# A change to a kernel

A Trainium2 kernel in raw Bass. Each change is traced through the code before it is run; then its result is given, and at the end why.

## The inputs

From the reference program:

~~~python
kernel_name = 'mk_gnn_preln_d2_gnn_r8_7e9b3a'
~~~

The reference program's inputs, by name, type and shape:

~~~text
x: float32 [6250, 96]
src: int32 [106250]
dst: int32 [106250]
edge_attr_32: float32 [106250, 32]
L0_gnn_mW1: float32 [128, 96]
L0_gnn_mb1: float32 [96]
L0_gnn_mW2: float32 [96, 96]
L0_gnn_mb2: float32 [96]
L0_gnn_gW1: float32 [128, 96]
L0_gnn_gb1: float32 [96]
L0_gnn_gW2: float32 [96, 1]
L0_gnn_gb2: float32 [1]
L0_gnn_uW1: float32 [192, 96]
L0_gnn_ub1: float32 [96]
L0_gnn_uW2: float32 [96, 96]
L0_gnn_ub2: float32 [96]
L0_gnn_ln_g: float32 [96]
L0_gnn_ln_b: float32 [96]
L1_gnn_W_self1: float32 [96, 96]
L1_gnn_W_neigh1: float32 [96, 96]
L1_gnn_W_pool: float32 [96, 96]
L1_gnn_b_pool: float32 [96]
L1_gnn_W_self2: float32 [96, 96]
L1_gnn_W_neigh2: float32 [96, 96]
L1_gnn_g1: float32 [96]
L1_gnn_beta1: float32 [96]
L1_gnn_g2: float32 [96]
L1_gnn_beta2: float32 [96]
~~~

## The kernel

This version passes the check below. Parts that the changes do not touch are left out, as marked.

~~~python
from contextlib import ExitStack
import concourse.bass as bass
from concourse import mybir
F32 = mybir.dt.float32
I32 = mybir.dt.int32
ALU = mybir.AluOpType
ACT = mybir.ActivationFunctionType
P = 128
N, E, D, DE = 6250, 106250, 96, 32
GROUP = 4
CHUNK = 4 * P
NCH = -(-N // CHUNK)
NPAD = NCH * CHUNK
NT = NPAD // P
LAST = N - (NCH - 1) * CHUNK
ET = -(-E // (P * GROUP)) * GROUP
EPAD = ET * P
NG = ET // GROUP
RING = 4
ROW0 = 2 * D
ROW1 = 2 * D + 1
BN_EPS = LN_EPS = 1e-5
class Step:
    def __init__(self, turn, slot, unroll, count):
        self.turn, self.slot, self.unroll, self.count = turn, slot, unroll, count
    def item(self, lag=0):
        slot, turn = self.slot - lag, self.turn
        while slot < 0:
            slot, turn = slot + self.unroll, turn - 1
        at = turn * self.unroll + slot
        if isinstance(at, int) and not 0 <= at < self.count:
            return None
        return at, slot, turn
# ... lines 34 to 41 left out
def walk_edges(engine, lags, body):
    walk(engine, NG, lags, RING, 2 * RING, body)
def walk_nodes(engine, lags, body):
    walk(engine, NCH, lags, 2, 6, body)
def wait(engine, sem, value):
    if not isinstance(value, int) or value > 0:
        engine.wait_ge(sem, value)
def hold(engine, passed):
    engine.sem_inc(passed, 1)
def gnn(nc, x, src_lanes, dst_lanes, dst_next_lanes, dst_ext, edge_attr_t,
        mW1, mb1, mW2, mb2, gW1, gb1, gW2, gb2, uW1, ub1, uW2, ub2, ln_g, ln_b,
        W_self1, W_neigh1, W_pool, b_pool, W_self2, W_neigh2, g1, beta1, g2, beta2, out):
    with ExitStack() as ctx:
        def sb(name, shape, dt=F32):
            return ctx.enter_context(nc.sbuf_tensor(name, shape, dt))
        def sem(name):
            return ctx.enter_context(nc.semaphore(name))
        def sems(name, n):
            return [sem(f"{name}{i}") for i in range(n)]
# ... lines 61 to 66 stand in the diff
        sum_feat = sb("sum_feat", [D + 1, NPAD])
        max_feat = sb("max_feat", [D, NPAD])
        rows = sb("rows", [P, RING, GROUP * ROW1])
        indices = sb("indices", [P, RING, GROUP], I32)
        stream = sb("stream", [D, RING, GROUP * P])
        pre = sb("pre", [P, 2, GROUP * ROW0])
        gate_act = sb("gate_act", [P, 2, GROUP, D])
        msg = sb("msg", [P, 2, GROUP, D + 1])
        logit = sb("logit", [P, 2, GROUP])
        tanh = sb("tanh", [P, 2, GROUP])
        gate = sb("gate", [P, 2, GROUP])
        onehot = sb("onehot", [P, 2, GROUP, P])
        scanned = sb("scanned", [D, 2, GROUP * P])
        ends = sb("ends", [P, 2, GROUP, D])
        h_tile = sb("h_tile", [P, 2, 4, D])
        h_chunk = sb("h_chunk", [D + 1, 2, CHUNK])
        u_chunk = sb("u_chunk", [D + 1, 2, CHUNK])
        y_tile = sb("y_tile", [P, 2, 4, D])
        out_rows = sb("out_rows", [P, 2, 4 * ROW1])
        mean_chunk, shifted, y_chunk = u_chunk, scanned, h_chunk
        stats = sb("stats", [P, 2, 4, 6])
        mv = sb("mv", [P, 2, 4, 2])
        rstd = sb("rstd", [P, 2, 4])
        nmr = sb("nmr", [P, 2, 4])
# ... lines 91 to 97 stand in the diff
        ident = sb("ident", [P, P])
        columns = sb("columns", [P, P])
        lane = sb("lane", [P, 1])
        ones = sb("ones", [P, P])
# ... lines 102 to 112 left out
        shift_ln = sb("shift_ln", [P, D])
        w_pool = sb("w_pool", [D + 1, D])
        w_self = sb("w_self", [D, 2, D])
        w_neigh = sb("w_neigh", [D, 2, D])
        bn_scale = sb("bn_scale", [D, 2])
        bn_shift = sb("bn_shift", [D, 2])
        bn_stats = sb("bn_stats", [D, 2, NCH, 6])
# ... lines 120 to 124 left out
        ps = ctx.enter_context(nc.psum_tensor("ps", [P, 8, 512], F32))
        edges_loaded = sem("edges_loaded")
# ... lines 127 to 136 stand in the diff
        base_spread = sem("base_spread")
        dst_ready = sem("dst_ready")
        sums_zero = sem("sums_zero")
# ... lines 140 to 145 left out
        a_eps = sem("a_eps")
        a_rstd = sem("a_rstd")
        a_nmr = sem("a_nmr")
        a_h = sem("a_h")
# ... lines 150 to 155 stand in the diff
        attr_loaded = sems("attr_loaded", RING)
        index_loaded = sems("index_loaded", RING)
        gathered = sems("gathered", RING)
# ... lines 159 to 166 left out
        summed = sem("summed")
# ... lines 168 to 176 left out
        c_ln = sem("c_ln")
# ... lines 178 to 184 left out
        c_copied = sem("c_copied")
        c_kept = sem("c_kept")
        c_pool = sem("c_pool")
        c_evac = sem("c_evac")
        c_stored = sems("c_stored", 2)
        mask_loaded = sems("mask_loaded", RING)
        index1_loaded = sems("index1_loaded", RING)
        gathered1 = sems("gathered1", RING)
# ... lines 193 to 195 left out
        onehot1_done = sem("onehot1_done")
        turned_back = sem("turned_back")
# ... lines 198 to 206 stand in the diff
        e_kept = sem("e_kept")
        e_bn = sem("e_bn")
# ... lines 209 to 214 left out
        f_stored = sems("f_stored", 2)
        block = ctx.enter_context(nc.Block())
# ... lines 217 to 238 stand in the diff
                    wait(sp, a_evac, at + 1)
# ... lines 240 to 253 stand in the diff
                    at, slot, turn = c
                    wait(sp, c_evac, at + 1)
                    sp.dma_start(tile_rows(table1)[:, bass.ds(at * 4, 4), :],
                                 out_rows[:, slot, :].rearrange("p (t f) -> p t f", f=ROW1))\
                      .then_inc(c_stored[slot], 16)
            walk_nodes(sp, 4, store1)
            sp.wait_ge(same_stored, 16)
            sp.wait_ge(pre_product, NG)
            for slot in range(RING):
# ... lines 263 to 276 stand in the diff
                    wait(sp, f_added, at + 1)
                    sp.dma_start(out[:, bass.ds(at * 4, 4), :], y_tile[:, slot, :, :]).then_inc(f_stored[slot], 16)
            walk_nodes(sp, 3, store_out)
            sp.wait_ge(f_stored[0], 16 * ((NCH + 1) // 2))
            sp.wait_ge(f_stored[1], 16 * (NCH // 2))
        @block.gpsimd
        def _(pool):
            nc.gpsimd.memset(power[:, :], -0.5).then_inc(consts_made, 1)
            nc.gpsimd.memset(ident[:, :], 0.0).then_inc(consts_made, 1)
            nc.gpsimd.memset(ones[:, :], 1.0).then_inc(consts_made, 1)
            pool.wait_ge(consts_made, 3)
            nc.gpsimd.affine_select(out=ident[:, :], in_=ident[:, :], compare_op=ALU.not_equal, fill=1.0,
                                    base=0, pattern=[[-1, P]], channel_multiplier=1).then_inc(consts_made, 1)
            nc.gpsimd.iota(columns[:, :], [[1, P]], 0, 0, allow_small_or_imprecise_dtypes=True)\
              .then_inc(columns_made, 1)
# ... lines 292 to 305 stand in the diff
                    wait(pool, a_stats, at + 1)
                    wait(pool, a_rstd, at)
                    hold(pool, pool_passed)
                    nc.gpsimd.tensor_scalar(var_eps[:, :], mv[:, slot, :, 1], LN_EPS, None, ALU.add)\
# ... lines 310 to 313 left out
                    nc.gpsimd.tensor_tensor(rstd[:, slot, :], var_eps[:, :], power[:, :], ALU.pow)\
                      .then_inc(a_rstd, 1)
# ... lines 316 to 329 stand in the diff
                wait(pool, pre_added, at - RING + 1)
                hold(pool, pool_passed)
                for j in range(GROUP):
                    nc.gpsimd.indirect_dma_start(
                        rows[:, slot, j * ROW0:(j + 1) * ROW0], None, table0[:, :],
                        bass.IndirectOffsetOnAxis(ap=indices[:, slot, j:j + 1], axis=0)).then_inc(gathered[slot], 16)
            walk_edges(pool, 0, gather0)
            def update(step):
                if (c := step.item(1)):
# ... lines 339 to 341 left out
                    hold(pool, pool_passed)
                    nc.gpsimd.tensor_scalar(var_eps[:, :], mv[:, slot, :, 1], LN_EPS, None, ALU.add)\
# ... lines 344 to 348 left out
                if (c := step.item(2)):
# ... lines 350 to 352 left out
                    hold(pool, pool_passed)
                    nc.gpsimd.tensor_scalar(var_eps2[:, :], mv[:, slot, :, 1], LN_EPS, None, ALU.add)\
                      .then_inc(c_eps2, 1)
# ... lines 356 to 367 stand in the diff
                at, slot, turn = step.item()
                wait(pool, index1_loaded[slot], (turn + 1) * 16)
                wait(pool, picked, at - RING + 1)
                hold(pool, pool_passed)
                for j in range(GROUP):
                    nc.gpsimd.indirect_dma_start(
                        rows[:, slot, j * ROW1:(j + 1) * ROW1], None, table1[:, :],
                        bass.IndirectOffsetOnAxis(ap=indices[:, slot, j:j + 1], axis=0)).then_inc(gathered1[slot], 16)
            walk_edges(pool, 0, gather1)
            pool.wait_ge(e_bn, 2)
            nc.gpsimd.tensor_scalar(bn_c[:, 0:2], bn_mv[:, :, 1], BN_EPS, None, ALU.add).then_inc(e_pow, 1)
# ... lines 379 to 381 left out
        def _(act):
            def load(to, of):
                act.dma_start(to, of).then_inc(weights_loaded, 16)
# ... lines 385 to 394 left out
            load(w_gate[:, :], gW2.rearrange("n a -> (n a)").partition_broadcast(P))
            load(b_gate[:, :], gb2.partition_broadcast(P))
# ... lines 397 to 403 left out
            load(scale_ln[:, :], ln_g.partition_broadcast(P))
            load(shift_ln[:, :], ln_b.partition_broadcast(P))
            load(w_pool[0:D, :], W_pool)
            load(w_pool[D:D + 1, :], row(b_pool))
            for k, (s, n, g, b) in enumerate(((W_self1, W_neigh1, g1, beta1), (W_self2, W_neigh2, g2, beta2))):
                load(w_self[:, k, :], s)
                load(w_neigh[:, k, :], n)
                load(bn_scale[:, k:k + 1], col(g))
            act.dma_start(bn_shift[:, 0:1], col(beta1)).then_inc(weights_loaded, 16)
            act.dma_start(bn_shift[:, 1:2], col(beta2)).then_inc(weights_loaded, 16)
            def prepare(step):
                if (c := step.item(1)):
# ... lines 416 to 418 left out
                    wait(act, a_kept, 2 * (at - 1))
                    for j in range(4):
                        last = nc.scalar.activation(h_tile[:, slot, j, :], x_nodes[:, bass.ds(at * 4 + j, 1), :]
# ... lines 422 to 424 left out
                if (c := step.item(3)):
# ... lines 426 to 428 left out
                    nc.scalar.activation(pre[:, slot, :].rearrange("p (b f) -> p b f", b=2),
                                         ps[:, 2 + 2 * slot:4 + 2 * slot, 0:2 * ROW0], ACT.Copy).then_inc(a_evac, 1)
            walk_nodes(act, 3, prepare)
            act.wait_ge(a_stored[0], 16 * ((NCH + 1) // 2))
            act.wait_ge(a_stored[1], 16 * (NCH // 2))
            def edges0(step):
# ... lines 435 to 440 left out
                if (c := step.item(0)):
                    at, slot, turn = c
                    z = pre[:, slot % 2, :].rearrange("p (t k f) -> p t k f", t=GROUP, k=2)
                    wait(act, pre_added, at + 1)
                    wait(act, logits_done, at - 1)
                    nc.scalar.activation(gate_act[:, slot % 2, :, :], z[:, :, 1, :], ACT.Gelu).then_inc(gate_gelu, 1)
                    wait(act, summed, at - 1)
# ... lines 448 to 454 stand in the diff
                    wait(act, c_nmr, at + 1)
                    wait(act, c_stored[slot], turn * 16)
                    for j in range(4):
                        last = nc.scalar.activation(out_rows[:, slot, j * ROW1:j * ROW1 + D],
                                                    x_nodes[:, bass.ds(at * 4 + j, 1), :]
# ... lines 460 to 462 left out
                if (c := step.item(0)):
# ... lines 464 to 466 left out
                    nc.scalar.activation(u_chunk[0:D, slot, :], ps[0:D, slot, :], ACT.Gelu).then_inc(c_gelu, 1)
                if (c := step.item(4)):
                    at, slot, turn = c
                    wait(act, c_pool, at + 1)
                    nc.scalar.activation(out_rows[:, slot, :].rearrange("p (t f) -> p t f", f=ROW1)[:, :, D + 1:ROW1],
                                         ps[:, 6 + slot, 0:4 * D].rearrange("p (t f) -> p t f", f=D), ACT.Relu)\
                      .then_inc(c_evac, 1)
            walk_nodes(act, 4, update)
            def edges1(step):
                if (c := step.item(1)):
# ... lines 477 to 479 left out
                    for j in range(GROUP):
                        last = nc.scalar.activation(ends[:, slot % 2, j, :], ps[:, 2 + slot % 2, j * D:(j + 1) * D],
                                                    ACT.Copy, scale=is_end[:, bass.ds(at * GROUP + j, 1)])
                    last.then_inc(ends_done, 1)
            walk_edges(act, 1, edges1)
            def outs(step):
                if (c := step.item(2)):
                    at, slot, turn = c
                    wait(act, e_out, at + 1)
                    nc.scalar.activation(sum_feat[0:D, bass.ds(at * CHUNK, CHUNK)], ps[0:D, 2 + slot, :], ACT.Copy)
                    nc.scalar.activation(max_feat[:, bass.ds(at * CHUNK, CHUNK)], ps[0:D, 4 + slot, :], ACT.Copy)\
                      .then_inc(e_kept, 1)
            walk_nodes(act, 2, outs)
            act.wait_ge(e_bn, 8)
            def finish(step):
                if (c := step.item(0)):
                    at, slot, turn = c
                    wait(act, f_leaky, at - 1)
                    nc.scalar.activation(shifted[:, slot, :], sum_feat[0:D, bass.ds(at * CHUNK, CHUNK)], ACT.Identity,
                                         bias=bn_c[:, 2:3], scale=bn_a[:, 0:1]).then_inc(f_shift, 1)
            walk_nodes(act, 0, finish)
# ... lines 501 to 514 stand in the diff
                    wait(pe, a_h, at + 1)
                    wait(pe, a_copied, at - 1)
                    for j in range(4):
                        last = nc.tensor.transpose(ps[0:D, slot, j * P:(j + 1) * P], h_tile[:, slot, j, :], ident[:, :])
                    last.then_inc(a_turned, 1)
                if (c := step.item(2)):
                    at, slot, turn = c
                    wait(pe, a_copied, at + 1)
                    wait(pe, a_evac, at - 1)
                    for j in range(4):
                        last = nc.tensor.matmul(ps[:, 2 + 2 * slot + j // 2, (j % 2) * ROW0:(j % 2 + 1) * ROW0],
                                                h_chunk[:, slot, j * P:(j + 1) * P], w_table0[:, :],
# ... lines 527 to 532 stand in the diff
            nc.tensor.matmul(ps[0:D + 1, 7, 0:D], w_m2t[:, :], w_u1_agg[:, :], start=True, stop=True)\
              .then_inc(u1_product, 1)
            pe.wait_ge(a_evac, NCH)
            pe.wait_ge(a_copied, NCH)
            def edges0(step):
                if (c := step.item(0)):
# ... lines 539 to 541 left out
                    for j in range(GROUP):
                        last = nc.tensor.matmul(
# ... lines 544 to 550 stand in the diff
                    wait(pe, window_added, 4 * (at - 1))
                    for j in range(GROUP):
# ... lines 553 to 563 stand in the diff
                    wait(pe, c_gelu, at - 1)
                    nc.tensor.matmul(ps[0:D, slot, :], w_u1_h[:, :], h_feat[:, bass.ds(at * CHUNK, CHUNK)],
                                     start=True, stop=False)
                    nc.tensor.matmul(ps[0:D, slot, :], w_u1_sum[:, :], sum_feat[:, bass.ds(at * CHUNK, CHUNK)],
                                     start=False, stop=True).then_inc(c_u, 1)
                if (c := step.item(1)):
# ... lines 570 to 572 left out
                    for j in range(4):
                        last = nc.tensor.matmul(ps[:, 2 + slot, j * D:(j + 1) * D], u_chunk[:, slot, j * P:(j + 1) * P],
                                                w_u2[:, :], start=True, stop=True)
                    last.then_inc(c_update, 1)
                if (c := step.item(3)):
                    at, slot, turn = c
                    wait(pe, c_h, at + 1)
                    wait(pe, c_copied, at - 1)
                    for j in range(4):
                        last = nc.tensor.transpose(ps[0:D, 4 + slot, j * P:(j + 1) * P],
                                                   out_rows[:, slot, j * ROW1:j * ROW1 + D], ident[:, :])
                    last.then_inc(c_turned, 1)
                if (c := step.item(4)):
                    at, slot, turn = c
                    wait(pe, c_copied, at + 1)
                    wait(pe, c_evac, at - 1)
                    for j in range(4):
                        last = nc.tensor.matmul(ps[:, 6 + slot, j * D:(j + 1) * D], h_chunk[:, slot, j * P:(j + 1) * P],
                                                w_pool[:, :], start=True, stop=True)
                    last.then_inc(c_pool, 1)
            walk_nodes(pe, 4, update)
            pe.wait_ge(c_evac, NCH)
            pe.wait_ge(c_copied, NCH)
            pe.wait_ge(c_hs, NCH)
            def edges1(step):
                if (c := step.item(0)):
                    at, slot, turn = c
                    wait(pe, gathered1[slot], (turn + 1) * 64)
                    wait(pe, scan_done, at - 1)
                    for j in range(GROUP):
                        last = nc.tensor.transpose(ps[0:D, slot % 2, j * P:(j + 1) * P],
                                                   rows[:, slot, j * ROW1 + D + 1:(j + 1) * ROW1], ident[:, :])
                    last.then_inc(turned, 1)
                if (c := step.item(1)):
# ... lines 607 to 609 left out
                    for j in range(GROUP):
                        last = nc.tensor.transpose(ps[:, 2 + slot % 2, j * D:(j + 1) * D],
                                                   scanned[:, slot % 2, j * P:(j + 1) * P], ident[0:D, 0:D])
                    last.then_inc(turned_back, 1)
                if (c := step.item(2)):
# ... lines 615 to 617 left out
                    wait(pe, window1_added, 8 * (at - 1))
                    for j in range(GROUP):
                        nc.tensor.matmul(ps[0:D + 1, 4 + slot % 2, j * P:(j + 1) * P],
                                         rows[:, slot, j * ROW1:j * ROW1 + D + 1],
                                         onehot[:, slot % 2, j, :], start=True, stop=True)
                        last = nc.tensor.matmul(ps[0:D, 6 + slot % 2, j * P:(j + 1) * P], ends[:, slot % 2, j, :],
                                                onehot[:, slot % 2, j, :], start=True, stop=True)
                    last.then_inc(picked, 1)
            walk_edges(pe, 2, edges1)
# ... lines 627 to 649 stand in the diff
                    wait(pe, f_leaky, at + 1)
                    wait(pe, f_added, at - 1)
                    for j in range(4):
                        last = nc.tensor.transpose(ps[:, 6 + slot, j * D:(j + 1) * D],
                                                   y_chunk[0:D, slot, j * P:(j + 1) * P], ident[0:D, 0:D])
                    last.then_inc(f_turned, 1)
# ... lines 656 to 676 stand in the diff
                    nc.vector.bn_stats(stats[:, slot, j, :], of(j)).then_inc(done[0], 1)
                wait(dve, done[0], done[1])
                hold(dve, dve_passed)
# ... lines 680 to 682 left out
            def minus_mean_rstd(slot, done):
                nc.vector.scalar_tensor_tensor(out=nmr[:, slot, :], in0=mv[:, slot, :, 0], scalar=-1.0,
# ... lines 685 to 695 stand in the diff
                    wait(dve, a_rstd, at + 1)
                    wait(dve, a_h, at - 1)
                    minus_mean_rstd(slot, a_nmr)
                if (c := step.item(2)):
# ... lines 700 to 715 stand in the diff
                    dst_i[0:1, bass.ds(at * GROUP, GROUP)], engines=[mybir.EngineType.DVE], min_val=0, max_val=N,
                    skip_runtime_bounds_check_because="destinations are node numbers, the padding's is N")[1]
            def edges0(step):
                if (c := step.item(1)):
# ... lines 720 to 722 left out
                    for j in range(GROUP):
                        last = nc.vector.tensor_tensor_reduce(
                            out=gate_act[:, slot % 2, j, :], in0=gate_act[:, slot % 2, j, :], in1=w_gate[:, :],
                            scale=1.0, scalar=0.0, op0=ALU.mult, op1=ALU.add, accum_out=logit[:, slot % 2, j:j + 1])
                    last.then_inc(logits_done, 1)
                if (c := step.item(0)):
                    at, slot, turn = c
                    wait(dve, gathered[slot], (turn + 1) * 64)
                    wait(dve, pre_product, at + 1)
                    wait(dve, msg_gelu, at - 1)
                    nc.vector.tensor_tensor(pre[:, slot % 2, :].rearrange("p (b f) -> p b f", b=2),
# ... lines 734 to 749 stand in the diff
                    if one:
                        at, slot, turn = one
                        last = nc.vector.tensor_scalar(onehot[:, slot % 2, j, :], columns[:, :],
                                                       dst_rel[:, bass.ds(at * GROUP + j, 1)],
# ... lines 754 to 766 stand in the diff
                    wait(dve, c_rstd2, at + 1)
                    wait(dve, c_h, at - 1)
                    minus_mean_rstd(slot, c_nmr)
                if (c := step.item(1)):
                    at, slot, turn = c
                    wait(dve, c_update, at + 1)
                    nc.vector.tensor_tensor(h_tile[:, slot, :, :], ps[:, 2 + slot, 0:4 * D]
                                            .rearrange("p (t f) -> p t f", f=D),
                                            h_nodes[:, bass.ds(at * 4, 4), :], ALU.add).then_inc(c_hs, 1)
                    wait(dve, c_hs, at + 1)
                    moments(lambda j: h_tile[:, slot, j, :], slot, (c_bn, 4 * at + 4), c_stats)
                if (c := step.item(2)):
                    at, slot, turn = c
                    wait(dve, c_rstd, at + 1)
                    for j in range(4):
                        last = nc.vector.tensor_scalar(y_tile[:, slot, j, :], h_tile[:, slot, j, :],
                                                       mv[:, slot, j, 0:1], rstd[:, slot, j:j + 1],
# ... lines 784 to 806 stand in the diff
            dve.wait_ge(sums_cleared, 1)
            def edges1(step):
                if (c := step.item(0)):
# ... lines 810 to 813 left out
                    nc.vector.tensor_tensor_scan(scanned[:, slot % 2, :], stream[:, slot, :], ps[0:D, slot % 2, :],
                                                 0.0, ALU.mult, ALU.max).then_inc(scan_done, 1)
                one, three = step.item(1), step.item(3)
                if one:
                    wait(dve, picked, one[0] - 1)
                if three:
                    wait(dve, picked, three[0] + 1)
                    base = bases(three[0])
                for j in range(GROUP):
                    if one:
                        at, slot, turn = one
                        last = nc.vector.tensor_scalar(onehot[:, slot % 2, j, :], columns[:, :],
                                                       dst_rel[:, bass.ds(at * GROUP + j, 1)], None, ALU.is_equal)
                        if j == GROUP - 1:
                            last.then_inc(onehot1_done, 1)
                    if three:
                        at, slot, turn = three
                        window = sum_feat[:, bass.ds(base[j], P)]
                        wait(dve, window1_added, (at * GROUP + j) * 2)
                        nc.vector.tensor_tensor(window, window, ps[0:D + 1, 4 + slot % 2, j * P:(j + 1) * P], ALU.add)\
                          .then_inc(window1_added, 1)
                        window = max_feat[:, bass.ds(base[j], P)]
# ... lines 836 to 855 stand in the diff
                    hold(dve, dve_passed)
                    width = LAST if isinstance(at, int) and at == NCH - 1 else CHUNK
                    for k, kept in enumerate((sum_feat, max_feat)):
                        nc.vector.bn_stats(bn_stats[:, k, bass.ds(at, 1), :].rearrange("p a f -> p (a f)"),
                                           kept[0:D, bass.ds(at * CHUNK, width)]).then_inc(e_stats, 1)
            walk_nodes(dve, 2, outs)
            dve.wait_ge(e_stats, 2 * NCH)
# ... lines 863 to 866 left out
            nc.vector.tensor_tensor(bn_a[:, :], bn_scale[:, :], bn_rstd[:, :], ALU.mult).then_inc(e_bn, 1)
            dve.wait_ge(e_bn, 3)
            nc.vector.tensor_tensor(bn_am[:, :], bn_a[:, :], bn_mv[:, :, 0], ALU.mult).then_inc(e_bn, 1)
            dve.wait_ge(e_bn, 4)
            nc.vector.tensor_tensor(bn_am[:, :], bn_shift[:, :], bn_am[:, :], ALU.subtract).then_inc(e_bn, 1)
            dve.wait_ge(e_bn, 5)
            nc.vector.tensor_tensor(bn_c[:, 2:3], bn_am[:, 0:1], bn_am[:, 1:2], ALU.add).then_inc(e_bn, 3)
            dve.wait_ge(e_kept, NCH)
            def finish(step):
                if (c := step.item(0)):
                    at, slot, turn = c
                    wait(dve, f_shift, at + 1)
                    nc.vector.scalar_tensor_tensor(out=shifted[:, slot, :],
                                                   in0=max_feat[:, bass.ds(at * CHUNK, CHUNK)], scalar=bn_a[:, 1:2],
                                                   in1=shifted[:, slot, :], op0=ALU.mult, op1=ALU.add)\
                      .then_inc(f_sum, 1)
                if (c := step.item(1)):
# ... lines 884 to 886 left out
                    nc.vector.scalar_tensor_tensor(out=y_chunk[0:D, slot, :], in0=shifted[:, slot, :], scalar=0.01,
                                                   in1=shifted[:, slot, :], op0=ALU.mult, op1=ALU.max)\
                      .then_inc(f_leaky, 1)
                if (c := step.item(2)):
# ... lines 891 to 893 left out
                    nc.vector.tensor_tensor(y_tile[:, slot, :, :],
                                            ps[:, 6 + slot, 0:4 * D].rearrange("p (t f) -> p t f", f=D),
                                            x_nodes[:, bass.ds(at * 4, 4), :], ALU.add).then_inc(f_added, 1)
# ... lines 897 to 930 left out
~~~

## The check

Each version is built for the chip and then run in the instruction-level simulator with its race detector on. The run must end, and the outputs must be finite and agree with the reference within bounds. A version can fail by a data race, a semaphore race, a deadlock, NaN or inf, wrong values, a read of memory that it has not written, or a refusal by the build. The simulator fills memory that was never written with NaN and refuses most reads of bytes that still belong to an earlier tile.

## Change 1, to the kernel above

~~~diff
--- before.py
+++ after.py
@@ -61,6 +61,7 @@
         table0 = nc.dram_tensor("table0", (NPAD, ROW0), F32)
         table1 = nc.dram_tensor("table1", (NPAD, ROW1), F32)
         same_dst = nc.dram_tensor("same_dst", (EPAD,), F32)
+        inv_degree = nc.dram_tensor("inv_degree", (NPAD,), F32)
         x_nodes = sb("x_nodes", [P, NT, D])
         h_nodes = sb("h_nodes", [P, NT, D])
         h_feat = sb("h_feat", [D + 1, NPAD])
@@ -91,7 +92,7 @@
         var_eps = sb("var_eps", [P, 4])
         var_eps2 = sb("var_eps2", [P, 4])
         power = sb("power", [P, 4])
-        degree = sb("degree", [D + 1, 2, CHUNK])
+        degree = sb("degree", [P, NT])
         dst_i = sb("dst_i", [P, ET], I32)
         dst_rel = sb("dst_rel", [P, ET])
         is_end = sb("is_end", [P, ET])
@@ -127,10 +128,11 @@
         pool_passed = sem("pool_passed")
         dve_passed = sem("dve_passed")
         weights_loaded = sem("weights_loaded")
-        x_loaded = sem("x_loaded")
+        x_loaded = sems("x_loaded", 3)
         consts_made = sem("consts_made")
         columns_made = sem("columns_made")
         cleared = sem("cleared")
+        biases_made = sem("biases_made")
         same_made = sem("same_made")
         same_stored = sem("same_stored")
         dst_float = sem("dst_float")
@@ -150,6 +152,7 @@
         a_turned = sem("a_turned")
         a_copied = sem("a_copied")
         a_kept = sem("a_kept")
+        a_shifted = sem("a_shifted")
         a_product = sem("a_product")
         a_evac = sem("a_evac")
         a_stored = sems("a_stored", 2)
@@ -198,9 +201,10 @@
         ends_done = sem("ends_done")
         picked = sem("picked")
         window1_added = sem("window1_added")
-        e_degree = sem("e_degree")
-        e_recip = sem("e_recip")
-        e_spread = sem("e_spread")
+        degree_moved = sem("degree_moved")
+        degree_inverted = sem("degree_inverted")
+        inverse_stored = sem("inverse_stored")
+        inverse_loaded = sems("inverse_loaded", 2)
         e_mean = sem("e_mean")
         e_out = sem("e_out")
         e_stats = sem("e_stats")
@@ -217,22 +221,22 @@
         staging = rows[:, :, :].rearrange("p a b -> p (a b)").bitcast(I32)
         row_dst = staging[:, 0:ET]
         row_prev = staging[:, ET:2 * ET]
-        next_i = staging[:, 2 * ET:3 * ET]
+        next_i = is_end[:, :].bitcast(I32)
         same = onehot[:, :, :, :].rearrange("p a b c -> p (a b c)")[:, 0:ET]
         N_EDGE_LOADS, N_WEIGHT_LOADS = 4, 27
+        X_PIECES = ((0, 1), (1, 4), (4, NCH))
         def rows0(slot):
             return rows[:, slot, 0:GROUP * ROW0]
         def tile_rows(t):
             return t.rearrange("(t p) f -> p t f", p=P)
         @block.sync
         def _(sp):
-            sp.dma_start(dst_i[:, :], dst_lanes).then_inc(edges_loaded, 16)
+            for k, (a, b) in enumerate(X_PIECES):
+                sp.dma_start(x_nodes[:, a * 4:b * 4, :], x[:, a * 4:b * 4, :]).then_inc(x_loaded[k], 16)
             sp.dma_start(row_dst, dst_ext[1:EPAD + 1].rearrange("(p t) -> p t", p=P)).then_inc(edges_loaded, 16)
             sp.dma_start(row_prev, dst_ext[0:EPAD].rearrange("(p t) -> p t", p=P)).then_inc(edges_loaded, 16)
+            sp.dma_start(dst_i[:, :], dst_lanes).then_inc(edges_loaded, 16)
             sp.dma_start(next_i, dst_next_lanes).then_inc(edges_loaded, 16)
-            sp.dma_start(x_nodes[:, :, :], x).then_inc(x_loaded, 16)
-            sp.wait_ge(same_made, 1)
-            sp.dma_start(same_dst.rearrange("(p t) -> p t", p=P), same).then_inc(same_stored, 16)
             def store0(step):
                 if (c := step.item(3)):
                     at, slot, turn = c
@@ -240,14 +244,16 @@
                     sp.dma_start(tile_rows(table0)[:, bass.ds(at * 4, 4), :],
                                  pre[:, slot, :].rearrange("p (t f) -> p t f", f=ROW0)).then_inc(a_stored[slot], 16)
             walk_nodes(sp, 3, store0)
+            sp.wait_ge(same_made, 1)
+            sp.dma_start(same_dst.rearrange("(p t) -> p t", p=P), same).then_inc(same_stored, 16)
             def load0(step):
                 at, slot, turn = step.item()
+                wait(sp, gathered[slot], turn * 64)
+                sp.dma_start(indices[:, slot, :], src_lanes[:, bass.ds(at * GROUP, GROUP)])\
+                  .then_inc(index_loaded[slot], 16)
                 wait(sp, pre_product, at - RING + 1)
                 sp.dma_start(stream[0:DE, slot, :], edge_attr_t[:, bass.ds(at * CHUNK, CHUNK)])\
                   .then_inc(attr_loaded[slot], 16)
-                wait(sp, gathered[slot], turn * 64)
-                sp.dma_start(indices[:, slot, :], src_lanes[:, bass.ds(at * GROUP, GROUP)])\
-                  .then_inc(index_loaded[slot], 16)
             walk_edges(sp, 0, load0)
             def store1(step):
                 if (c := step.item(4)):
@@ -263,14 +269,26 @@
                 sp.wait_ge(gathered[slot], 64 * (NG // RING))
             def load1(step):
                 at, slot, turn = step.item()
+                wait(sp, gathered1[slot], turn * 64)
+                sp.dma_start(indices[:, slot, :], src_lanes[:, bass.ds(at * GROUP, GROUP)])\
+                  .then_inc(index1_loaded[slot], 16)
                 wait(sp, scan_done, at - RING + 1)
                 sp.dma_start(stream[:, slot, :],
                              same_dst[bass.ds(at * CHUNK, CHUNK)].partition_broadcast(D))\
                   .then_inc(mask_loaded[slot], 16)
-                wait(sp, gathered1[slot], turn * 64)
-                sp.dma_start(indices[:, slot, :], src_lanes[:, bass.ds(at * GROUP, GROUP)])\
-                  .then_inc(index1_loaded[slot], 16)
             walk_edges(sp, 0, load1)
+            sp.wait_ge(window1_added, 2 * ET)
+            sp.dma_start(degree[:, :], sum_feat[D:D + 1, :].rearrange("a (p t) -> a p t", p=P)).then_inc(degree_moved, 16)
+            sp.wait_ge(degree_inverted, 2)
+            sp.dma_start(inv_degree.rearrange("(p t) -> p t", p=P), degree[:, :]).then_inc(inverse_stored, 16)
+            sp.wait_ge(inverse_stored, 16)
+            def load_inverse(step):
+                at, slot, turn = step.item()
+                wait(sp, e_mean, at - 1)
+                sp.dma_start(stream[:, slot, :],
+                             inv_degree[bass.ds(at * CHUNK, CHUNK)].partition_broadcast(D))\
+                  .then_inc(inverse_loaded[slot], 16)
+            walk_nodes(sp, 0, load_inverse)
             def store_out(step):
                 if (c := step.item(3)):
                     at, slot, turn = c
@@ -292,14 +310,6 @@
             nc.gpsimd.iota(lane[:, :], [[0, 1]], 0, 1, allow_small_or_imprecise_dtypes=True)\
               .then_inc(columns_made, 1)
             pool.wait_ge(columns_made, 2)
-            nc.gpsimd.memset(h_chunk[D:D + 1, :, :], 1.0).then_inc(cleared, 1)
-            nc.gpsimd.memset(h_feat[D:D + 1, :], 1.0).then_inc(cleared, 1)
-            nc.gpsimd.memset(u_chunk[D:D + 1, :, :], 1.0).then_inc(cleared, 1)
-            pool.wait_ge(cleared, 3)
-            nc.gpsimd.memset(max_feat[:, :], 0.0).then_inc(cleared, 1)
-            pool.wait_ge(cleared, 4)
-            for j in range(GROUP):
-                nc.gpsimd.memset(out_rows[:, :, j * ROW1 + D:j * ROW1 + D + 1], 1.0).then_inc(cleared, 1)
             def prepare(step):
                 if (c := step.item(0)):
                     at, slot, turn = c
@@ -316,14 +326,18 @@
                 if (c := step.item(2)):
                     at, slot, turn = c
                     wait(pool, a_h, at + 1)
-                    nc.gpsimd.tensor_copy(h_nodes[:, bass.ds(at * 4, 4), :], h_tile[:, slot, :, :]).then_inc(a_kept, 1)
-                    wait(pool, a_copied, at + 1)
-                    nc.gpsimd.tensor_copy(h_feat[0:D, bass.ds(at * CHUNK, CHUNK)], h_chunk[0:D, slot, :])\
-                      .then_inc(a_kept, 1)
+                    if isinstance(at, int) and at == 0:
+                        pool.wait_ge(weights_loaded, 16 * N_WEIGHT_LOADS)
+                    hold(pool, pool_passed)
+                    chunk = x_nodes[:, bass.ds(at * 4, 4), :]
+                    nc.gpsimd.tensor_tensor(chunk, chunk, shift_ln[:, :].unsqueeze(1).to_broadcast([P, 4, D]), ALU.add)\
+                      .then_inc(a_shifted, 1)
             walk_nodes(pool, 2, prepare)
+            pool.wait_ge(a_shifted, NCH)
+            nc.gpsimd.memset(h_feat[D:D + 1, :], 1.0).then_inc(biases_made, 1)
             pool.wait_ge(a_stored[0], 16 * ((NCH + 1) // 2))
             pool.wait_ge(a_stored[1], 16 * (NCH // 2))
-            pool.wait_ge(dst_ready, 3)
+            pool.wait_ge(same_made, 1)
             def gather0(step):
                 at, slot, turn = step.item()
                 wait(pool, index_loaded[slot], (turn + 1) * 16)
@@ -356,12 +370,7 @@
                     wait(pool, c_eps2, at + 1)
                     nc.gpsimd.tensor_tensor(rstd[:, slot, :], var_eps2[:, :], power[:, :], ALU.pow)\
                       .then_inc(c_rstd2, 1)
-                if (c := step.item(4)):
-                    at, slot, turn = c
-                    wait(pool, c_copied, at + 1)
-                    nc.gpsimd.tensor_copy(h_feat[0:D, bass.ds(at * CHUNK, CHUNK)], h_chunk[0:D, slot, :])\
-                      .then_inc(c_kept, 1)
-            walk_nodes(pool, 4, update)
+            walk_nodes(pool, 2, update)
             pool.wait_ge(c_stored[0], 16 * ((NCH + 1) // 2))
             pool.wait_ge(c_stored[1], 16 * (NCH // 2))
             def gather1(step):
@@ -448,7 +457,7 @@
                     nc.scalar.activation(msg[:, slot % 2, :, 0:D], z[:, :, 0, :], ACT.Gelu).then_inc(msg_gelu, 1)
             act.wait_ge(u1_ready, 1)
             walk_edges(act, 1, edges0)
-            act.wait_ge(cleared, 8)
+            act.wait_ge(sums_zero, 7)
             def update(step):
                 if (c := step.item(3)):
                     at, slot, turn = c
@@ -501,14 +510,8 @@
         @block.tensor
         def _(pe):
             pe.wait_ge(consts_made, 4)
-            pe.wait_ge(dst_float, 1)
-            half = ET // 2
-            for k in range(2):
-                last = nc.tensor.matmul(ps[:, 6 + k, 0:half], ones[0:1, :], dst_rel[0:1, k * half:(k + 1) * half],
-                                        start=True, stop=True)
-            last.then_inc(base_spread, 1)
             pe.wait_ge(weights_loaded, 16 * N_WEIGHT_LOADS)
-            pe.wait_ge(cleared, 1)
+            pe.wait_ge(cleared, 2)
             def prepare(step):
                 if (c := step.item(1)):
                     at, slot, turn = c
@@ -527,6 +530,12 @@
                                                 start=True, stop=True)
                     last.then_inc(a_product, 1)
             walk_nodes(pe, 2, prepare)
+            pe.wait_ge(dst_float, 1)
+            half = ET // 2
+            for k in range(2):
+                last = nc.tensor.matmul(ps[:, 6 + k, 0:half], ones[0:1, :], dst_rel[0:1, k * half:(k + 1) * half],
+                                        start=True, stop=True)
+            last.then_inc(base_spread, 1)
             pe.wait_ge(dst_ready, 3)
             nc.tensor.transpose(ps[0:D, 6, 0:D], w_m2[:, :], ident[0:D, 0:D]).then_inc(m2_turned, 1)
             pe.wait_ge(m2_copied, 1)
@@ -544,7 +553,7 @@
                             ps[:, 2 * (slot % 2) + j // 2, (j % 2) * ROW0:(j % 2 + 1) * ROW0],
                             stream[0:DE, slot, j * P:(j + 1) * P], w_edge[:, :], start=True, stop=True)
                     last.then_inc(pre_product, 1)
-                if (c := step.item(1)):
+                if (c := step.item(2)):
                     at, slot, turn = c
                     wait(pe, msg_gelu, at + 1)
                     wait(pe, onehot_done, at + 1)
@@ -553,11 +562,11 @@
                         last = nc.tensor.matmul(ps[0:D + 1, 4 + slot % 2, j * P:(j + 1) * P], msg[:, slot % 2, j, :],
                                                 onehot[:, slot % 2, j, :], start=True, stop=True)
                     last.then_inc(summed, 1)
-            walk_edges(pe, 1, edges0)
+            walk_edges(pe, 2, edges0)
             pe.wait_ge(window_added, ET)
             pe.wait_ge(u1_ready, 2)
             pe.wait_ge(a_kept, 2 * NCH)
-            pe.wait_ge(cleared, 8)
+            pe.wait_ge(biases_made, 1)
             def update(step):
                 if (c := step.item(0)):
                     at, slot, turn = c
@@ -627,23 +636,17 @@
             pe.wait_ge(window1_added, 2 * ET)
             pe.wait_ge(c_kept, NCH)
             def outs(step):
-                if (c := step.item(0)):
-                    at, slot, turn = c
-                    wait(pe, e_recip, at + 1)
-                    wait(pe, e_mean, at - 1)
-                    nc.tensor.matmul(ps[0:D, slot, :], ones[D:D + 1, 0:D], degree[D:D + 1, slot, :],
-                                     start=True, stop=True).then_inc(e_spread, 1)
-                if (c := step.item(1)):
-                    at, slot, turn = c
-                    wait(pe, e_mean, at + 1)
-                    wait(pe, e_kept, at - 1)
-                    for k, near in enumerate((mean_chunk[0:D, slot, :], max_feat[:, bass.ds(at * CHUNK, CHUNK)])):
-                        nc.tensor.matmul(ps[0:D, 2 + 2 * k + slot, :], w_self[:, k, :],
-                                         h_feat[0:D, bass.ds(at * CHUNK, CHUNK)], start=True, stop=False)
-                        last = nc.tensor.matmul(ps[0:D, 2 + 2 * k + slot, :], w_neigh[:, k, :], near,
-                                                start=False, stop=True)
-                    last.then_inc(e_out, 1)
-            walk_nodes(pe, 1, outs)
+                at, slot, turn = step.item()
+                h = h_feat[0:D, bass.ds(at * CHUNK, CHUNK)]
+                wait(pe, e_kept, at - 1)
+                nc.tensor.matmul(ps[0:D, 4 + slot, :], w_self[:, 1, :], h, start=True, stop=False)
+                nc.tensor.matmul(ps[0:D, 4 + slot, :], w_neigh[:, 1, :], max_feat[:, bass.ds(at * CHUNK, CHUNK)],
+                                 start=False, stop=True)
+                nc.tensor.matmul(ps[0:D, 2 + slot, :], w_self[:, 0, :], h, start=True, stop=False)
+                wait(pe, e_mean, at + 1)
+                nc.tensor.matmul(ps[0:D, 2 + slot, :], w_neigh[:, 0, :], mean_chunk[0:D, slot, :],
+                                 start=False, stop=True).then_inc(e_out, 1)
+            walk_nodes(pe, 0, outs)
             def finish(step):
                 if (c := step.item(2)):
                     at, slot, turn = c
@@ -656,21 +659,9 @@
             walk_nodes(pe, 2, finish)
         @block.vector
         def _(dve):
-            dve.wait_ge(edges_loaded, 16 * N_EDGE_LOADS)
-            nc.vector.tensor_copy(dst_rel[:, :], dst_i[:, :]).then_inc(dst_float, 1)
-            nc.vector.tensor_tensor(same, row_dst, row_prev, ALU.is_equal).then_inc(same_made, 1)
-            nc.vector.tensor_tensor(is_end[:, :], dst_i[:, :], next_i, ALU.not_equal).then_inc(dst_float, 1)
-            dve.wait_ge(columns_made, 2)
-            nc.vector.tensor_scalar(lane[:, :], lane[:, :], float(P - 1), None, ALU.is_ge).then_inc(dst_float, 1)
-            dve.wait_ge(dst_float, 3)
-            nc.vector.tensor_scalar(is_end[:, :], is_end[:, :], lane[:, 0:1], None, ALU.max).then_inc(dst_ready, 1)
-            dve.wait_ge(base_spread, 1)
-            half = ET // 2
-            for k in range(2):
-                nc.vector.tensor_tensor(dst_rel[:, k * half:(k + 1) * half], dst_rel[:, k * half:(k + 1) * half],
-                                        ps[:, 6 + k, 0:half], ALU.subtract).then_inc(dst_ready, 1)
+            nc.vector.memset(h_chunk[D:D + 1, :, :], 1.0).then_inc(cleared, 1)
+            nc.vector.memset(u_chunk[D:D + 1, :, :], 1.0).then_inc(cleared, 1)
             nc.vector.memset(msg[:, :, :, D:D + 1], 1.0).then_inc(sums_zero, 1)
-            nc.vector.memset(sum_feat[:, :], 0.0).then_inc(sums_zero, 1)
             def moments(of, slot, done, ready):
                 hold(dve, dve_passed)
                 for j in range(4):
@@ -685,11 +676,14 @@
                                                in1=rstd[:, slot, :], op0=ALU.mult, op1=ALU.mult).then_inc(done, 1)
             def node_tile(t, at, j):
                 return t[:, bass.ds(at * 4 + j, 1), :].rearrange("p a f -> p (a f)")
-            dve.wait_ge(x_loaded, 16)
             def prepare(step):
                 if (c := step.item(0)):
                     at, slot, turn = c
                     wait(dve, a_nmr, at - 1)
+                    if isinstance(at, int):
+                        for k, (first, _) in enumerate(X_PIECES):
+                            if at == first:
+                                dve.wait_ge(x_loaded[k], 16)
                     moments(lambda j: node_tile(x_nodes, at, j), slot, (a_bn, 4 * at + 4), a_stats)
                 if (c := step.item(1)):
                     at, slot, turn = c
@@ -700,16 +694,36 @@
                     at, slot, turn = c
                     wait(dve, a_turned, at + 1)
                     wait(dve, a_product, at - 1)
-                    wait(dve, a_kept, 2 * (at - 1))
                     nc.vector.tensor_copy(h_chunk[0:D, slot, :], ps[0:D, slot, :]).then_inc(a_copied, 1)
+                    nc.vector.tensor_copy(h_nodes[:, bass.ds(at * 4, 4), :], h_tile[:, slot, :, :]).then_inc(a_kept, 1)
+                    wait(dve, a_copied, at + 1)
+                    nc.vector.tensor_copy(h_feat[0:D, bass.ds(at * CHUNK, CHUNK)], h_chunk[0:D, slot, :])\
+                      .then_inc(a_kept, 1)
             walk_nodes(dve, 2, prepare)
+            dve.wait_ge(edges_loaded, 16 * N_EDGE_LOADS)
+            nc.vector.tensor_tensor(same, row_dst, row_prev, ALU.is_equal).then_inc(same_made, 1)
+            nc.vector.tensor_copy(dst_rel[:, :], dst_i[:, :]).then_inc(dst_float, 1)
+            nc.vector.tensor_tensor(is_end[:, :], dst_i[:, :], next_i, ALU.not_equal).then_inc(dst_float, 1)
+            dve.wait_ge(columns_made, 2)
+            nc.vector.tensor_scalar(lane[:, :], lane[:, :], float(P - 1), None, ALU.is_ge).then_inc(dst_float, 1)
+            dve.wait_ge(dst_float, 3)
+            nc.vector.tensor_scalar(is_end[:, :], is_end[:, :], lane[:, 0:1], None, ALU.max).then_inc(dst_ready, 1)
+            dve.wait_ge(base_spread, 1)
+            half = ET // 2
+            for k in range(2):
+                nc.vector.tensor_tensor(dst_rel[:, k * half:(k + 1) * half], dst_rel[:, k * half:(k + 1) * half],
+                                        ps[:, 6 + k, 0:half], ALU.subtract).then_inc(dst_ready, 1)
+            nc.vector.memset(sum_feat[:, :], 0.0).then_inc(sums_zero, 1)
+            nc.vector.memset(max_feat[:, :], 0.0).then_inc(sums_zero, 1)
+            for j in range(GROUP):
+                nc.vector.memset(out_rows[:, :, j * ROW1 + D:j * ROW1 + D + 1], 1.0).then_inc(sums_zero, 1)
             dve.wait_ge(weights_loaded, 16 * N_WEIGHT_LOADS)
             dve.wait_ge(m2_turned, 1)
             nc.vector.tensor_copy(w_m2t[:, 0:D], ps[0:D, 6, 0:D]).then_inc(m2_copied, 1)
             nc.vector.tensor_scalar(b_gate[:, :], b_gate[:, :], 0.5, None, ALU.mult).then_inc(u1_ready, 1)
             dve.wait_ge(u1_product, 1)
             nc.vector.tensor_copy(w_u1_sum[:, :], ps[0:D + 1, 7, 0:D]).then_inc(u1_ready, 1)
-            dve.wait_ge(sums_zero, 2)
+            dve.wait_ge(sums_zero, 7)
             dve.wait_ge(same_stored, 16)
             def bases(at):
                 return nc.values_load_multi_w_load_instructions(
@@ -734,16 +748,16 @@
                                             rows0(slot).rearrange("p (b f) -> p b f", b=2),
                                             ps[:, 2 * (slot % 2):2 * (slot % 2) + 2, 0:2 * ROW0], ALU.add)\
                       .then_inc(pre_added, 1)
-                one, two = step.item(1), step.item(2)
+                one, three = step.item(1), step.item(3)
                 if one:
                     at, slot, turn = one
                     wait(dve, tanh_done, at + 1)
                     wait(dve, summed, at - 1)
                     nc.vector.tensor_scalar(gate[:, slot % 2, :], tanh[:, slot % 2, :], 0.5, 0.5, ALU.mult, ALU.add)\
                       .then_inc(gate_done, 1)
-                if two:
-                    wait(dve, summed, two[0] + 1)
-                    base = bases(two[0])
+                if three:
+                    wait(dve, summed, three[0] + 1)
+                    base = bases(three[0])
                 if one:
                     wait(dve, gate_done, one[0] + 1)
                 for j in range(GROUP):
@@ -754,13 +768,13 @@
                                                        gate[:, slot % 2, j:j + 1], ALU.is_equal, ALU.mult)
                         if j == GROUP - 1:
                             last.then_inc(onehot_done, 1)
-                    if two:
-                        at, slot, turn = two
+                    if three:
+                        at, slot, turn = three
                         window = sum_feat[:, bass.ds(base[j], P)]
                         wait(dve, window_added, at * GROUP + j)
                         nc.vector.tensor_tensor(window, window, ps[0:D + 1, 4 + slot % 2, j * P:(j + 1) * P], ALU.add)\
                           .then_inc(window_added, 1)
-            walk_edges(dve, 2, edges0)
+            walk_edges(dve, 3, edges0)
             def update(step):
                 if (c := step.item(3)):
                     at, slot, turn = c
@@ -784,23 +798,23 @@
                                                        ALU.subtract, ALU.mult)
                     last.then_inc(c_ln, 1)
                     y, chunk = y_tile[:, slot, :, :], x_nodes[:, bass.ds(at * 4, 4), :]
-                    wait(dve, c_ln, 4 * at + 1)
+                    wait(dve, c_ln, 3 * at + 1)
                     nc.vector.tensor_tensor(y, y, scale_ln[:, :].unsqueeze(1).to_broadcast([P, 4, D]), ALU.mult)\
                       .then_inc(c_ln, 1)
-                    wait(dve, c_ln, 4 * at + 2)
-                    nc.vector.tensor_tensor(y, y, shift_ln[:, :].unsqueeze(1).to_broadcast([P, 4, D]), ALU.add)\
-                      .then_inc(c_ln, 1)
-                    wait(dve, c_ln, 4 * at + 3)
+                    wait(dve, c_ln, 3 * at + 2)
                     nc.vector.tensor_tensor(chunk, chunk, y, ALU.add).then_inc(c_ln, 1)
-                    wait(dve, c_ln, 4 * at + 4)
+                    wait(dve, c_ln, 3 * at + 3)
                     moments(lambda j: node_tile(x_nodes, at, j), slot, (c_bn2, 4 * at + 4), c_stats2)
                 if (c := step.item(3)):
                     at, slot, turn = c
                     wait(dve, c_turned, at + 1)
                     wait(dve, c_pool, at - 1)
-                    wait(dve, c_kept, at - 1)
                     nc.vector.tensor_copy(h_chunk[0:D, slot, :], ps[0:D, 4 + slot, :]).then_inc(c_copied, 1)
+                    wait(dve, c_copied, at + 1)
+                    nc.vector.tensor_copy(h_feat[0:D, bass.ds(at * CHUNK, CHUNK)], h_chunk[0:D, slot, :])\
+                      .then_inc(c_kept, 1)
             dve.wait_ge(a_kept, 2 * NCH)
+            dve.wait_ge(a_shifted, NCH)
             walk_nodes(dve, 3, update)
             dve.wait_ge(c_u, NCH)
             nc.vector.memset(sum_feat[:, :], 0.0).then_inc(sums_cleared, 1)
@@ -836,20 +850,17 @@
                         nc.vector.tensor_tensor(window, window, ps[0:D, 6 + slot % 2, j * P:(j + 1) * P], ALU.max)\
                           .then_inc(window1_added, 1)
             walk_edges(dve, 3, edges1)
+            dve.wait_ge(degree_moved, 16)
+            nc.vector.tensor_scalar(degree[:, :], degree[:, :], 1.0, None, ALU.max).then_inc(degree_inverted, 1)
+            dve.wait_ge(degree_inverted, 1)
+            nc.vector.reciprocal(degree[:, :], degree[:, :]).then_inc(degree_inverted, 1)
             def outs(step):
                 if (c := step.item(0)):
                     at, slot, turn = c
-                    wait(dve, e_spread, at - 1)
-                    nc.vector.tensor_scalar(degree[D:D + 1, slot, :], sum_feat[D:D + 1, bass.ds(at * CHUNK, CHUNK)],
-                                            1.0, None, ALU.max).then_inc(e_degree, 1)
-                    wait(dve, e_degree, at + 1)
-                    nc.vector.reciprocal(degree[D:D + 1, slot, :], degree[D:D + 1, slot, :]).then_inc(e_recip, 1)
-                if (c := step.item(1)):
-                    at, slot, turn = c
-                    wait(dve, e_spread, at + 1)
+                    wait(dve, inverse_loaded[slot], (turn + 1) * 16)
                     wait(dve, e_out, at - 1)
                     nc.vector.tensor_tensor(mean_chunk[0:D, slot, :], sum_feat[0:D, bass.ds(at * CHUNK, CHUNK)],
-                                            ps[0:D, slot, :], ALU.mult).then_inc(e_mean, 1)
+                                            stream[:, slot, :], ALU.mult).then_inc(e_mean, 1)
                 if (c := step.item(2)):
                     at, slot, turn = c
                     wait(dve, e_kept, at + 1)
~~~

### Trace

1. Hunks in order.
- DRAM `inv_degree` is added. `degree` goes from [97, 2, 512] to [128, 52].
- Semaphores: `x_loaded` becomes three; `biases_made`, `a_shifted`, `degree_*` and `inverse_*` replace `e_degree`, `e_recip`, `e_spread`.
- `next_i` moves from `rows` to `is_end`.
- SP: x loads come first in three pieces, the `same` store follows `store0`, `load0` and `load1` load indices first, and a degree round trip plus `load_inverse` is added.
- Pool: memsets leave, `h_feat`/`h_nodes` copies leave, `shift_ln` is added into `x_nodes`, and gather0 waits `same_made`.
- ACT waits `sums_zero` 7 instead of `cleared` 8.
- PE: `base_spread` follows prepare, the edges0 sum has lag 2, and `outs` is rewritten.
- DVE: edge preparation follows prepare, memsets and copies arrive, edges0 has lag 3, `c_ln` counts 3 per chunk, and `outs` is rewritten.

2. Constants: NCH = 13, NPAD = 6656, NT = 52, ET = 832, NG = 208, half = 416. 6656 = 128*52, so `degree` holds one value per padded node. Its bytes per partition fall from 4096 to 208, so space is no question.

3. x pieces. Chunks 0, 1-3 and 4-12 are loaded under `x_loaded[0..2]`. DVE waits at 0, 1 and 4 only where `at` is a Python int. Does `at == 4` occur as an int? The body of `walk` is left out. Its call is `walk(engine, NCH, lags, 2, 6, body)`, and a lag of 4 with `at - 1` needs five static steps, which fits 6 as the static head. Step 4 is then inside it. Other engines reach x through `a_stats` or `a_nmr`. This rests partly on an unseen line.

4. Is `next_i` in `is_end` safe? The DMA fills it, and DVE waits `edges_loaded` 64 (four DMAs, full total). The `not_equal` then reads and writes the same 4-byte elements at the same addresses, and `dst_float` 3 precedes the next use. `row_dst` and `row_prev` take 1664 of 3088 elements of `rows`. They are read by the instruction that raises `same_made`, which gather0 awaits. Closed.

5. Store of `same`: SP finishes `store0`, then waits `same_made`. DVE raises that after its prepare, which needs nothing later from SP. DVE waits `same_stored` 16 before edges0 overwrites `onehot`. No cycle.

6. Prepare, middle trip s. DVE item 2 (chunk s-2) copies `h_chunk`, `h_nodes`, then waits `a_copied` and copies `h_feat`. The dropped `wait(dve, a_kept, 2 * (at - 1))` guarded Pool's reads; the reader of `h_chunk` is now an earlier DVE copy, on a queue the Trainium skill's PSUM page calls strict FIFO. That page's order is of the queue, but chunk s-1's `wait(dve, a_copied, at + 1)` also sits behind the chunk s-2 `h_feat` copy, and `moments` waits on later DVE work, whose `wait(dve, done[0], done[1])` stands between the two uses. PE's reads stay under `a_product`. ACT's `a_kept` wait of 2*(at-1) covers both copies through chunk at-2, hence `h_tile`.

7. Pool's add: could it touch `x_nodes` before a reader is done? `wait(pool, a_h, at + 1)` follows the ACT read, which follows the moments. `shift_ln` is awaited by `weights_loaded` at chunk 0. Deadlock? At step s Pool waits for h of chunk s-2, which needs nmr of s-2 (DVE step s-1, rstd already given) and `a_kept` of chunk s-4. No cycle. DVE waits `a_shifted` 13 before update. The result is x + shift + scaled y, as before; `c_ln` makes 3 increments with waits 3at+1, +2, +3.

8. Ones rows. `h_chunk` and `u_chunk` rows: `cleared` 2 on PE. `h_feat` row: `biases_made` 1 before update. `sums_zero`: msg 1, sum 1, max 1, out_rows 4, total 7; ACT and DVE both wait 7. PE reads msg after `onehot_done`, issued after DVE's wait. All memsets start at partition 0 or 96.

9. `base_spread` uses banks 6 and 7. Prepare uses 0-1 and 2-5, so no overlap with late ACT evacuation. PE then waits `dst_ready` 3 before bank 6 is reused. DVE's wait for `base_spread` needs only PE's prepare and `dst_float` 1, raised first by the `dst_rel` copy.

10. edges0, step s. PE makes product s, then sums chunk s-2. DVE makes onehot s-1 and adds window s-3. PE's sum needs onehot s-2 (DVE step s-1) and `window_added` 4*(s-3), chunks to s-4 (DVE step s-1). DVE step s-1 needs the sum of s-4 (PE step s-2) and product s-1 (PE step s-1, before its sum). ACT's msg for s needs sum s-2, PE step s. No cycle. Reuse by parity: onehot, msg and banks 4/5 are rewritten only after chunk at-2 is finished. Last: `window_added` 832 is reached.

11. `load0`: indices for at wait `gathered[slot]` at turn*64, that is gather at-4, which needs `pre_added` at-7, fed by stream loads already issued. `load1` likewise needs `picked` at-7. Each slot semaphore has one DMA at a time. Closed.

12. Update: `h_feat` for chunk at is rewritten after `c_turned`, which lies behind `c_u` of that chunk. `c_kept` 13 is awaited by PE. Pool's lag 2 still covers its items 1 and 2.

13. Degree. SP waits `window1_added` 1664 = 2*832. The DMA reads `sum_feat[D:D+1, :]` as [1,128,52] into [128,52]: a legal SBUF source on one partition, steps inside its row, 6656 elements on both sides. Is the leading size-1 dim accepted against a 2-D destination? No printed line settles it; the Trainium skill does not say. Element order agrees. DVE waits 16, takes max, waits 1, inverts; SP waits 2, stores, waits 16.

14. `load_inverse` writes `stream` slots 0 and 1. Edges1 scans precede the last window add, so they are free. It waits `e_mean` at-1, so chunk at-2 was consumed; DVE waits (turn+1)*16. At at = 12, slot 0, turn 6: 112 = 7 loads. Every byte of [96, 512] is written.

15. PE `outs`: banks 4+slot and 2+slot each hold one group, `start=True` first. `e_kept` at-1 frees both from ACT. At entry, `window1_added` 1664 frees 4-5, and the edges1 `picked` chain finished ACT's reads of 2-3. DVE's mean waits `e_out` at-1. ACT overwrites `sum_feat` and `max_feat` after `e_out`, behind DVE's and PE's reads. Deadlock: mean s needs out s-2; out s needs kept s-2. None.

16. Weighing: no order, count or value fault appears in the printed lines. The riskiest new access is the degree DMA, ordered by `sp.wait_ge(window1_added, 2 * ET)` and `dve.wait_ge(degree_moved, 16)`; its rank difference and the static x waits leave some doubt. The forecast is a pass.

Verdict before the run: it passes the check (chance of passing: 82 in 100).

### Result

The version passed the check.

## Why change 1 passed

A near version failed with a data race:

~~~text
RaceCondition: Serialization hazard (Pool instruction with Q7 core 0 writing SBUF partitions 96-111 then Pool instruction with Q7 core 6 writing SBUF partitions 96-111): the earlier instruction is Pool instruction #13 and engine Pool is only synchronized with Pool instructions through #11 when the current instruction issues; two Q7 cores both reading, or both writing, the same 16 SBUF partitions at the same time can corrupt data and hang the Pool engine (seen on trn2 hardware). Make the Pool engine wait for the earlier instruction's completion before it issues the current one.
Earlier instruction:
[cut]
~~~

From that version to this one:

~~~diff
--- before.py
+++ after.py
@@ -133,4 +133,5 @@
         columns_made = sem("columns_made")
         cleared = sem("cleared")
+        biases_made = sem("biases_made")
         same_made = sem("same_made")
         same_stored = sem("same_stored")
@@ -310,6 +311,4 @@
               .then_inc(columns_made, 1)
             pool.wait_ge(columns_made, 2)
-            nc.gpsimd.memset(u_chunk[D:D + 1, :, :], 1.0).then_inc(cleared, 1)
-            nc.gpsimd.memset(h_chunk[D:D + 1, :, :], 1.0).then_inc(cleared, 1)
             def prepare(step):
                 if (c := step.item(0)):
@@ -335,5 +334,6 @@
                       .then_inc(a_shifted, 1)
             walk_nodes(pool, 2, prepare)
-            nc.gpsimd.memset(h_feat[D:D + 1, :], 1.0).then_inc(cleared, 1)
+            pool.wait_ge(a_shifted, NCH)
+            nc.gpsimd.memset(h_feat[D:D + 1, :], 1.0).then_inc(biases_made, 1)
             pool.wait_ge(a_stored[0], 16 * ((NCH + 1) // 2))
             pool.wait_ge(a_stored[1], 16 * (NCH // 2))
@@ -458,5 +458,4 @@
             act.wait_ge(u1_ready, 1)
             walk_edges(act, 1, edges0)
-            act.wait_ge(cleared, 3)
             act.wait_ge(sums_zero, 7)
             def update(step):
@@ -568,5 +567,5 @@
             pe.wait_ge(u1_ready, 2)
             pe.wait_ge(a_kept, 2 * NCH)
-            pe.wait_ge(cleared, 3)
+            pe.wait_ge(biases_made, 1)
             def update(step):
                 if (c := step.item(0)):
@@ -661,4 +660,6 @@
         @block.vector
         def _(dve):
+            nc.vector.memset(h_chunk[D:D + 1, :, :], 1.0).then_inc(cleared, 1)
+            nc.vector.memset(u_chunk[D:D + 1, :, :], 1.0).then_inc(cleared, 1)
             nc.vector.memset(msg[:, :, :, D:D + 1], 1.0).then_inc(sums_zero, 1)
             def moments(of, slot, done, ready):
~~~

The weak place is Pool work on partitions 96-111. Pool cores count from the operand's start partition, so a memset of row `D:D + 1` (start 96) writes there with core 0, while a 128-partition operand uses core 6. Two cores must not write those 16 partitions unordered. That rule is the message's. The GPSIMD page says that consecutive Pool instructions do not synchronise the cores and warns of stale reads; it does not name the hazard of two cores writing.

The near version memset `u_chunk` and `h_chunk` on Pool just before `prepare`, with no Pool wait on `cleared`. The named pair is likely the `h_chunk` memset and the first 128-partition `nc.gpsimd.tensor_scalar` into `var_eps`.

This version issues both memsets on `nc.vector`. The `h_feat` memset stays on Pool, where the order is reversed: the `shift_ln` adds write with core 6, then core 0 writes. `pool.wait_ge(a_shifted, NCH)` orders that; whether its absence alone fails is not run. Afterwards `pe.wait_ge(biases_made, 1)` holds back PE's update, hence `c_update`, and DVE's `c_stats` work follows that. Pool's own waits in its update are left out.

The first kernel protected its start-96 memsets with `pool.wait_ge(cleared, 3)`.

On a chip. No chip run of this version is shown, and a pass in the simulator leaves that open.

The trace in hindsight. The forecast was right. Two sentences are false as written, without effect on the verdict. Step 1 says of Pool "memsets leave", but the `h_feat` memset stays on Pool, after `prepare`. Step 11 says "Each slot semaphore has one DMA at a time", but `gathered[slot]` takes four gathers per chunk; the waits are safe because they ask for the full 64. The pass rested on the order, count and deadlock checks of steps 4 to 15, but the real risk stayed unexamined: step 8 notes "All memsets start at partition 0 or 96" and does not ask which Pool core that start selects, and no step mentions `pool.wait_ge(a_shifted, NCH)`. Step 16 called the degree DMA riskiest; the near version failed elsewhere. Step 3 rested on the left-out body of `walk`; the clean run settles its static x waits for the simulator. It also settles step 13's doubt: the build accepts the [1, 128, 52] source against the [128, 52] destination. Step 15's claim about banks 2-3 leaned partly on left-out waits.

To carry over. When a Pool memset of a row starting at partition 96 is moved or loses its wait, find the neighbouring Pool compute instructions that write partitions 96-111 from start 0, and check that a Pool wait for completion or an explicit Pool drain stands between them in both directions.
